# A change to a kernel

A Trainium2 kernel in raw Bass. Each change is traced through the code before it is run; then its result is given, and at the end why.

## The kernel

This version passes the check below. Parts that the changes do not touch are left out, as marked.

~~~python
from contextlib import ExitStack
import concourse.bass as bass
from concourse import mybir
ALU = mybir.AluOpType
ACT = mybir.ActivationFunctionType
AX_X = mybir.AxisListType.X
F32 = mybir.dt.float32
F32R = mybir.dt.float32r
P = 128
BLOCK = 512
LN_EPS = 1e-5
LR = 0.01
WD = 0.01
MAX_ALR = 0.1
ADAM_EPS = 1e-8
def widths(D, E, HF):
    packs = []
    for names in ((("Wk", D), ("Wv", D), ("W1", D), ("Wlr", D), ("blr", 1), ("vectors", 7 + E * HF // D)),
                  (("W2", D), ("W2T", D), ("Wq", D), ("rW", E), ("rb", E), ("b2", D))):
        pack, first = {}, 0
        for name, width in names:
            pack[name] = (first, width)
            first += width
        packs.append((pack, first))
    return packs
def memory_and_experts(nc, x, early, late, fW1, fW2, out):
    B, S, D = x.shape
    E, H, HF = fW1.shape
    N = B * S
    T = N // P
    NB = N // BLOCK
    TB = BLOCK // P
    C = HF // P
    assert D == P and H == P and T == NB * TB
    UB = E * C
    STEPS = NB * E
    PIECES = 4
    GRAD_SCALE = 2.0 * MAX_ALR / D
    x_v = x.rearrange("b s d -> (b s) d").rearrange("(p t) d -> p t d", p=P)
    out_v = out.rearrange("b s d -> (b s) d").rearrange("(p t) d -> p t d", p=P)
    with ExitStack() as ctx:
        def sb(name, shape, dt=F32):
            return ctx.enter_context(nc.sbuf_tensor(name, shape, dt))
        def sem(name):
            return ctx.enter_context(nc.semaphore(name))
        bank = [ctx.enter_context(nc.psum_tensor(f"bank{i}", [P, BLOCK], F32)) for i in range(8)]
# ... lines 47 to 49 left out
        xnT = sb("xnT", [P, N])
        kT = sb("kT", [P, N])
        vT = sb("vT", [P, N])
        sig1 = sb("sig1", [P, N])
        s1 = sb("s1", [P, N])
        h1T = sb("h1T", [P, N])
        sig2 = sb("sig2", [P, N])
        s2 = sb("s2", [P, N])
        alrT = sb("alrT", [P, N])
        qT = sb("qT", [P, N])
        k_tok = sb("k_tok", [P, T, D])
        h1_tok = sb("h1_tok", [P, T, D])
        dz2_tok = kT[:].rearrange("p (t d) -> p t d", d=D)
        dz1_tok = h1T[:].rearrange("p (t d) -> p t d", d=D)
        hvT, dh1T = vT, vT
        dpT = alrT
        u2T, dz2T = sig2, sig2
        d2T = sig2
        u1T, dz1T = sig1, sig1
        d1T = s1
        r_sig1, r_h1T, r_sig2, rT = s1, xnT, s2, vT
        zT = alrT
        zt_tok = h1_tok
        z_hi = sb("z_hi", [P, N], F32R)
        z_lo = sb("z_lo", [P, N], F32R)
        fW_raw = sb("fW_raw", [P, E * HF])
        fW1_hi = sb("fW1_hi", [P, E * HF], F32R)
        fW1_lo = sb("fW1_lo", [P, E * HF], F32R)
# ... lines 78 to 80 left out
        def buffers(*tensors):
            return [tensor[:, i * BLOCK:(i + 1) * BLOCK] for tensor in tensors for i in range(NB)]
        g_buf = buffers(sig1, h1T, k_tok[:].rearrange("p t d -> p (t d)"))
        G_RING = len(g_buf)
# ... lines 85 to 89 left out
        def part(pack, at, name):
            first, width = at[name]
            return pack[:, first:first + width]
        wk_sb, wv_sb, w1_sb, wlr_b, blr_b, cols = (part(early_sb, early_at, n) for n in early_at)
        w2_sb, w2T_sb, wq_sb, rw_sb, rb_b, _ = (part(late_sb, late_at, n) for n in late_at)
        BK, BQ, BV, B1, B2, G, BB, FB1 = range(8)
# ... lines 96 to 114 left out
        early_in, late_in, fw1_in, fw2_in = (sem(n) for n in ("early_in", "late_in", "fw1_in", "fw2_in"))
        out_done = sem("out_done")
        zeroed, ident_ready, half_ready, table_ready, ramp_ready = (sem(n) for n in (
            "zeroed", "ident_ready", "half_ready", "table_ready", "ramp_ready"))
        b2_zeroed, b2_in, fw_hi_done, fw_lo_done = (sem(n) for n in (
            "b2_zeroed", "b2_in", "fw_hi_done", "fw_lo_done"))
        dve_step = sem("dve_step")
        vpe_ready = [sem(f"vpe_ready{i}") for i in range(5)]
        rstd_ready = [sem(f"rstd_ready{i}") for i in range(5)]
        xn_ready, k_mm, kT_ready, v_mm, vT_ready, z1_mm, sig1_ready = (sem(n) for n in (
            "xn_ready", "k_mm", "kT_ready", "v_mm", "vT_ready", "z1_mm", "sig1_ready"))
        s1_done, h1_done, hv_done, alr_mm, alr_ready, z2_mm, sig2_ready, s2_done = (sem(n) for n in (
            "s1_done", "h1_done", "hv_done", "alr_mm", "alr_ready", "z2_mm", "sig2_ready", "s2_done"))
        e_done, u2_done, d2_done, dz2_done, dh1_mm, dh1_done, u1_done, d1_done, dz1_done = (
            sem(n) for n in ("e_done", "u2_done", "d2_done", "dz2_done", "dh1_mm", "dh1_done",
                             "u1_done", "d1_done", "dz1_done"))
        tr_mm, tr_out, q_mm, qT_ready, gw2_mm, gw1_mm, w2n_ready, w1n_ready, bn_ready = (
            sem(n) for n in ("tr_mm", "tr_out", "q_mm", "qT_ready", "gw2_mm", "gw1_mm",
                             "w2n_ready", "w1n_ready", "bn_ready"))
        rz1_mm, rsig1_ready, rh1_done, rz2_mm, rsig2_ready, r_done, r_tr = (sem(n) for n in (
            "rz1_mm", "rsig1_ready", "rh1_done", "rz2_mm", "rsig2_ready", "r_done", "r_tr"))
        x1_ready, zt_ready, zt_tr, zT_ready, zhi_done, zlo_done = (
            sem(n) for n in ("x1_ready", "zt_ready", "zt_tr",
                             "zT_ready", "zhi_done", "zlo_done"))
        lg_mm, lg_shift, ex_ready, w_ready, w_tr, wT_ready = (sem(n) for n in (
            "lg_mm", "lg_shift", "ex_ready", "w_ready", "w_tr", "wT_ready"))
        rs1_done, rs2_done, shift_ready, lg_read, dp_done = (sem(n) for n in (
            "rs1_done", "rs2_done", "shift_ready", "lg_read", "dp_done"))
        h_mm, g_done, y_mm, b2_mm, init_done, acc_done, yn_done = (sem(n) for n in (
            "h_mm", "g_done", "y_mm", "b2_mm", "init_done", "acc_done", "yn_done"))
        WAVE = ["v", "dh1", "dz2", "qa", "z2", "k", "z1", "gw2", "h1", "alr", "dz1", "kp", "qb", "x", "gw1"]
        LAG = {"dh1": -1, "dz2": -1, "z2": 0, "v": 1, "k": 0, "gw2": -1, "z1": 1, "h1": 0,
               "alr": 1, "dz1": -1, "kp": 2, "x": 3, "gw1": -1}
        def wave(w):
            for what in WAVE:
                b = w + LAG.get(what, 0)
                if what == "qa" and w == NB:
                    yield "q", 1
                elif what == "qb" and w >= NB - 1:
                    yield "q", 0 if w < NB else 2
                elif what[0] != "q" and 0 <= b < NB:
                    yield what, b
        TURNS = [("x", 0), ("x", 1), ("x", 2)]
        for w in range(NB + 1):
            TURNS += [step for step in wave(w) if step[0] in ("x", "k", "h1", "dz2", "dz1")]
        PARTS = [(TB * b, TB) for b in range(NB - 1)] + [(T - TB, TB // 2), (T - TB // 2, TB // 2)]
        def part_tiles(q):
            return slice(PARTS[q][0], sum(PARTS[q]))
        def turn(kind, b):
            return TURNS.index((kind, b))
        WARM_UP = 28
        H_BANK, Y_BANK, B2_BANK = (0, 1, 5), (6, 2), 3
        AHEAD = 2
        NORM_R, RESIDUAL, NORM_Z, Y_STATS, Y_NORM, Z_LOW, LOGITS_SHIFT, ROUTE = -2, -1, 0, 1, 2, 2, 4, (5, 6)
        R_TR, Z_TR, LOGITS, EXP, W_TR, B2_TERM = -2, 2, 3, 5, 7, 8
        def due(position, slot):
            b, rest = divmod(slot - position, E)
            return b + 1 if rest == 0 and 0 <= b < NB - 1 else None
        RZ1, RZ2 = (0, 1, 2, 0), (3, 5, 6, 2)
        def tiles(b):
            return range(TB * b, TB * b + TB)
        def cut(tensor, b):
            return tensor[:, b * BLOCK:(b + 1) * BLOCK]
        def tok(tensor, b):
            return tensor[:, TB * b:TB * b + TB, :]
        def col(i):
            return cols[:, i:i + 1]
        def bank3(i):
            return bank[i][:].rearrange("p (t d) -> p t d", d=P)
        block = ctx.enter_context(nc.Block())
        @block.sync
        def _(sp):
            def load_x(b):
                sp.dma_start(tok(x_tok, b), tok(x_v, b)).then_inc(x_in[b], 16)
# ... lines 189 to 194 left out
            sp.dma_start(fW_raw[:].rearrange("p (e f) -> p e f", f=HF),
                         fW1.rearrange("e h f -> h e f")).then_inc(fw1_in, 16)
            sp.dma_start(fW2_sb[:].rearrange("p (e h) -> p e h", h=H),
                         fW2.rearrange("e (c f) h -> f (e c) h", f=P)).then_inc(fw2_in, 16)
# ... lines 199 to 208 left out
        def _(pool):
            pool.memset(ident[:], 0.0).then_inc(zeroed, 1)
            pool.wait_ge(zeroed, 1)
            pool.affine_select(out=ident[:], in_=ident[:], compare_op=ALU.not_equal, fill=1.0, base=0,
                               pattern=[[-1, P]], channel_multiplier=1).then_inc(ident_ready, 1)
            pool.memset(minus_half[:], -0.5).then_inc(half_ready, 1)
            pool.wait_ge(half_ready, 1)
            def rsqrt(ln, b, where=None):
                where = where or slice(TB * b, TB * b + TB)
                pool.wait_ge(vpe_ready[ln], b + 1)
                pool.tensor_tensor(rstd[:, ln, where], vpe[:, ln, where],
                                   minus_half[:, 0:where.stop - where.start],
                                   ALU.pow).then_inc(rstd_ready[ln], 1)
            rsqrt(LX, 0)
            rsqrt(LX, 1)
            rsqrt(LX, 2)
            rsqrt(LX, 3)
            pool.iota(ramp[:], pattern=[[0, TB], [-1, E]], base=E, channel_multiplier=0,
                      allow_small_or_imprecise_dtypes=True).then_inc(ramp_ready, 1)
            pool.memset(b2_diag[:], 0.0).then_inc(b2_zeroed, 1)
            def split_weights(piece):
                if piece == 0:
                    pool.wait_ge(fw1_in, 16)
                s = slice(piece * E * HF // PIECES, (piece + 1) * E * HF // PIECES)
                pool.tensor_scalar(fW1_hi[:, s], fW_raw[:, s], 1.0, 0.0, ALU.mult, ALU.add).then_inc(fw_hi_done, 1)
                pool.wait_ge(fw_hi_done, piece + 1)
                pool.tensor_tensor(fW1_lo[:, s], fW_raw[:, s], fW1_hi[:, s].bitcast(F32),
                                   ALU.subtract).then_inc(fw_lo_done, 1)
            split_weights(0)
            for w in range(NB):
                pool.wait_ge(h1_done, w + 1)
                pool.wait_ge(vT_ready, w + 1)
                pool.tensor_tensor(cut(hvT, w), cut(h1T, w), cut(vT, w), ALU.subtract).then_inc(hv_done, 1)
                if w + 1 < PIECES:
                    split_weights(w + 1)
                pool.wait_ge(u2_done, w + 1)
                pool.tensor_tensor(cut(d2T, w), cut(s2, w), cut(u2T, w), ALU.subtract).then_inc(d2_done, 1)
                pool.wait_ge(u1_done, w + 1)
                pool.tensor_tensor(cut(d1T, w), cut(s1, w), cut(u1T, w), ALU.subtract).then_inc(d1_done, 1)
            rsqrt(LR_, 0)
            rsqrt(LZ, 0)
            rsqrt(L1, 0)
            for slot in range(-AHEAD, STEPS):
                b = due(NORM_R, slot)
                if b:
# ... lines 254 to 264 left out
        def _(pe):
            def mm(out_, lhsT, rhs, start=True, stop=True):
                return pe.matmul(out_, lhsT, rhs, start=start, stop=stop)
            def transposed(kind, b, pieces):
                n = turn(kind, b)
                if n:
                    pe.wait_ge(tr_out, n)
                for i in range(TB):
                    last = pe.transpose(bank[7][:, i * P:(i + 1) * P], pieces(i), ident[:])
                last.then_inc(tr_mm, 1)
            def feature_major_x(b):
                pe.wait_ge(xn_ready, b + 1)
                transposed("x", b, lambda i: xn_tok[:, TB * b + i, :])
            def token_major(kind, source, b, ready):
                pe.wait_ge(ready, b + 1)
                transposed(kind, b, lambda i: source[:, b * BLOCK + i * P:b * BLOCK + (i + 1) * P])
            def k_product(b):
                pe.wait_ge(tr_out, turn("x", b) + 1)
                if b:
                    pe.wait_ge(kT_ready, b)
                mm(bank[1][:], wk_sb, cut(xnT, b)).then_inc(k_mm, 1)
            def q_product(b):
                pe.wait_ge(late_in, 16)
                if b:
                    pe.wait_ge(qT_ready, b)
                else:
                    pe.wait_ge(kT_ready, NB)
                mm(bank[1][:], wq_sb, cut(xnT, b)).then_inc(q_mm, 1)
            def v_product(b):
                if b:
                    pe.wait_ge(alr_ready, b)
                mm(bank[2][:], wv_sb, cut(xnT, b)).then_inc(v_mm, 1)
            def alr_product(b):
                pe.wait_ge(vT_ready, b + 1)
                mm(bank[2][:], wlr_b, cut(xnT, b)).then_inc(alr_mm, 1)
            def z1_product(b):
                pe.wait_ge(kT_ready, b + 1)
                if b:
                    pe.wait_ge(sig1_ready, b)
                    pe.wait_ge(s1_done, b)
                mm(bank[3][:], w1_sb, cut(kT, b)).then_inc(z1_mm, 1)
            def z2_product(b):
                pe.wait_ge(h1_done, b + 1)
                if b == 0:
                    pe.wait_ge(late_in, 16)
                else:
                    pe.wait_ge(sig2_ready, b)
                    pe.wait_ge(s2_done, b)
                mm(bank[5][:], w2_sb, cut(h1T, b)).then_inc(z2_mm, 1)
            def dh1_product(b):
                pe.wait_ge(dz2_done, b + 1)
                if b:
                    pe.wait_ge(dh1_done, b)
                mm(bank[6][:], w2T_sb, cut(dz2T, b)).then_inc(dh1_mm, 1)
            def gradient(into, left, right, b, kind, done):
                pe.wait_ge(tr_out, turn(kind, b) + 1)
                for t in tiles(b):
                    last = mm(into, left[:, t, :], right[:, t, :], start=(t == 0), stop=(t == T - 1))
                if b == NB - 1:
                    last.then_inc(done, 1)
            def keep_clock(scratch, count):
                for _ in range(count):
                    pe.transpose(bank[scratch][:, 0:P], ident[:], ident[:])
            pe.wait_ge(ident_ready, 1)
            keep_clock(6, WARM_UP)
            feature_major_x(0)
            pe.wait_ge(early_in, 16)
            k_product(0)
            feature_major_x(1)
            v_product(0)
            z1_product(0)
            k_product(1)
            alr_product(0)
            feature_major_x(2)
            steps = {
                "dh1": dh1_product, "z2": z2_product, "v": v_product, "z1": z1_product,
                "alr": alr_product, "kp": k_product, "q": q_product, "x": feature_major_x,
# ... lines 342 to 344 left out
                "dz1": lambda b: token_major("dz1", dz1T, b, dz1_done),
                "gw2": lambda b: gradient(bank[0][:, 0:P], h1_tok, dz2_tok, b, "dz2", gw2_mm),
                "gw1": lambda b: gradient(bank[4][:, 0:P], k_tok, dz1_tok, b, "dz1", gw1_mm),
            }
            for w in range(NB + 1):
                for what, b in wave(w):
                    steps[what](b)
            q_product(NB - 1)
            def rz1_product(b):
                if b == 0:
                    pe.wait_ge(w1n_ready, 1)
                pe.wait_ge(qT_ready, NB)
                if b == NB - 1:
                    pe.wait_ge(rs1_done, 1)
                mm(bank[RZ1[b]][:], w1n[:], cut(qT, b)).then_inc(rz1_mm, 1)
            def rz2_product(b):
                pe.wait_ge(rh1_done, b + 1)
                if b == 0:
                    pe.wait_ge(w2n_ready, 1)
                    pe.wait_ge(dh1_done, NB)
                if b == NB - 1:
                    pe.wait_ge(rs1_done, 3)
                mm(bank[RZ2[b]][:], w2n[:], cut(r_h1T, b)).then_inc(rz2_mm, 1)
            def r_transpose(b):
                pe.wait_ge(r_done, b + 1)
                if b:
                    pe.wait_ge(lg_read, b)
                for i in range(TB):
                    last = pe.transpose(bank[4][:, i * P:(i + 1) * P],
                                        rT[:, b * BLOCK + i * P:b * BLOCK + (i + 1) * P], ident[:])
                last.then_inc(r_tr, 1)
            def z_transpose(b):
                pe.wait_ge(zt_ready, b + 1)
                if b:
                    pe.wait_ge(zhi_done, b)
                    pe.wait_ge(wT_ready, b)
                else:
                    pe.wait_ge(dh1_done, NB)
                for i, t in enumerate(tiles(b)):
                    last = pe.transpose(bank[7][:, i * P:(i + 1) * P], zt_tok[:, t, :], ident[:])
                last.then_inc(zt_tr, 1)
            def logits(b):
                pe.wait_ge(zT_ready, b + 1)
                pe.wait_ge(x1_ready, b + 1)
                for i, t in enumerate(tiles(b)):
                    last = mm(bank[4][:, i * E:(i + 1) * E], zT[:, t * P:(t + 1) * P], rw_sb)
                last.then_inc(lg_mm, 1)
            def w_transpose(b):
                pe.wait_ge(w_ready, b + 1)
                pe.wait_ge(zhi_done, b + 1)
                pe.transpose(bank[7][0:TB * E, 0:P], w_tok[:, TB * b:TB * b + TB, :].rearrange("p t e -> p (t e)"),
                             ident[:]).then_inc(w_tr, 1)
            def b2_term(b):
                if b == 0:
                    pe.wait_ge(b2_in, 16 * TB)
                    pe.wait_ge(rs2_done, 1)
                else:
                    pe.wait_ge(init_done, b)
                pe.wait_ge(wT_ready, b + 1)
                mm(bank[B2_BANK][:], wT[:, b * P:(b + 1) * P], b2_diag[:]).then_inc(b2_mm, 1)
            keep_clock(7, 6)
            rz1_product(0)
# ... lines 407 to 418 left out
            logits(0)
            def product3(into, w_hi, w_lo, a_hi, a_lo, start, stop):
                mm(into, w_hi, a_hi, start=start, stop=False)
                mm(into, w_lo, a_hi, start=False, stop=False)
                return mm(into, w_hi, a_lo, start=False, stop=stop)
            def hidden(n):
                j, i = divmod(n, UB)
                s = slice(i * P, (i + 1) * P)
                if i == 0:
                    pe.wait_ge(zhi_done, j + 1)
                    pe.wait_ge(zlo_done, j + 1)
                if n >= len(H_BANK):
                    pe.wait_ge(g_done, n - len(H_BANK) + 1)
                product3(bank[H_BANK[n % len(H_BANK)]][:], fW1_hi[:, s], fW1_lo[:, s], cut(z_hi, j), cut(z_lo, j),
                         True, True).then_inc(h_mm, 1)
            def output(m):
                e = m % E
                into = bank[Y_BANK[m % len(Y_BANK)]]
                pe.wait_ge(g_done, C * m + C)
                if m >= len(Y_BANK):
                    pe.wait_ge(acc_done, m - len(Y_BANK) + 1)
                for i in range(TB):
                    for c in range(C):
                        last = mm(into[:, i * P:(i + 1) * P], g_buf[(C * m + c) % G_RING][:, i * P:(i + 1) * P],
                                  fW2_sb[:, (e * C + c) * H:(e * C + c + 1) * H], start=(c == 0), stop=(c == C - 1))
                last.then_inc(y_mm, 1)
            pe.wait_ge(fw_lo_done, PIECES)
            pe.wait_ge(rs1_done, NB)
            pe.wait_ge(rs2_done, 2)
# ... lines 448 to 470 left out
        def _(act):
            def copy(dst, src, s, **kw):
                act.activation(dst, src, ACT.Identity, **kw).then_inc(s, 1)
            def sigmoid(b, product, source, into, bias, s):
                act.wait_ge(product, b + 1)
                act.activation(cut(into, b), source[:], ACT.Sigmoid, bias=bias).then_inc(s, 1)
            def transposed(kind, b, into):
                n = turn(kind, b)
                act.wait_ge(tr_mm, n + 1)
                act.activation(into, bank3(7), ACT.Identity).then_inc(tr_out, 1)
            def xnT_out(b):
                transposed("x", b, cut(xnT, b).rearrange("p (t d) -> p t d", d=P))
            def kT_out(b):
                act.wait_ge(k_mm, b + 1)
                copy(cut(kT, b), bank[1][:], kT_ready, bias=col(BK))
            def sig1_out(b):
                sigmoid(b, z1_mm, bank[3], sig1, col(B1), sig1_ready)
            def vT_out(b):
                act.wait_ge(v_mm, b + 1)
                copy(cut(vT, b), bank[2][:], vT_ready, bias=col(BV))
            def qT_out(b):
                act.wait_ge(q_mm, b + 1)
                copy(cut(qT, b), bank[1][:], qT_ready, bias=col(BQ))
            def alr_out(b):
                sigmoid(b, alr_mm, bank[2], alrT, blr_b, alr_ready)
            act.wait_ge(half_ready, 1)
            act.activation(gb_tmp[:, 0:1], minus_half[:, 0:1], ACT.Sigmoid).then_inc(table_ready, 1)
            xnT_out(0)
            act.wait_ge(early_in, 16)
            kT_out(0)
            xnT_out(1)
            vT_out(0)
            sig1_out(0)
            kT_out(1)
            alr_out(0)
            xnT_out(2)
            steps = {
                "z2": lambda b: sigmoid(b, z2_mm, bank[5], sig2, col(B2), sig2_ready),
                "v": vT_out, "z1": sig1_out, "alr": alr_out, "kp": kT_out, "q": qT_out, "x": xnT_out,
                "k": lambda b: transposed("k", b, tok(k_tok, b)),
                "h1": lambda b: transposed("h1", b, tok(h1_tok, b)),
                "dz2": lambda b: transposed("dz2", b, tok(dz2_tok, b)),
                "dz1": lambda b: transposed("dz1", b, tok(dz1_tok, b)),
            }
            for w in range(NB + 1):
                for what, b in wave(w):
                    if what in steps:
                        steps[what](b)
            qT_out(NB - 1)
            def rsig1_out(b):
                if b == 0:
                    act.wait_ge(bn_ready, 1)
                    act.wait_ge(dz1_done, NB)
                sigmoid(b, rz1_mm, bank[RZ1[b]], r_sig1, bn[:, 0:1], rsig1_ready)
            def rsig2_out(b):
                sigmoid(b, rz2_mm, bank[RZ2[b]], r_sig2, bn[:, 1:2], rsig2_ready)
            def zT_out(b):
                act.wait_ge(zt_tr, b + 1)
                copy(cut(zT, b), bank[7][:], zT_ready, scale=col(G), bias=col(BB))
                copy(cut(z_hi, b), bank[7][:], zhi_done, scale=col(G), bias=col(BB))
            def exponentials(b):
                act.wait_ge(lg_shift, b + 1)
                act.activation(tok(ex, b), tok(lg, b), ACT.Exp).then_inc(ex_ready, 1)
            def wT_out(b):
                act.wait_ge(w_tr, b + 1)
                copy(wT[:, b * P:(b + 1) * P], bank[7][0:TB * E, 0:P], wT_ready)
            rsig1_out(0)
# ... lines 538 to 546 left out
            def gelu(n):
                act.wait_ge(h_mm, n + 1)
                if n >= G_RING:
                    act.wait_ge(y_mm, (n - G_RING) // C + 1)
                act.activation(g_buf[n % G_RING], bank[H_BANK[n % len(H_BANK)]][:], ACT.Gelu,
                               bias=col(FB1 + n % UB)).then_inc(g_done, 1)
            for slot in range(-AHEAD, STEPS):
                if slot + AHEAD < STEPS:
# ... lines 555 to 565 left out
        def _(dve):
            steps = [0]
            def step(ins):
                ins.then_inc(dve_step, 1)
                steps[0] += 1
                return steps[0]
            def link(ins):
                count = step(ins)
                yield
                dve.wait_ge(dve_step, count)
            def run(*pieces):
                pieces = list(pieces)
                while pieces:
                    pieces = [p for p in pieces if next(p, "end") != "end"]
            def advance(pieces, count):
                for _ in range(count):
                    next(pieces, None)
            def span(b):
                return slice(TB * b, TB * b + TB)
            def statistics(ln, where, source):
                for i, t in enumerate(where):
                    last = dve.bn_stats(stats[:, t, :], source(i, t))
                yield from link(last)
                for t in where:
                    last = dve.bn_aggr(mv[:, ln, t, :], stats[:, t, :])
                yield from link(last)
            def plus_eps(ln, where):
                dve.tensor_scalar(vpe[:, ln, where], mv[:, ln, where, 1], LN_EPS, None,
                                  ALU.add).then_inc(vpe_ready[ln], 1)
            def normalise(ln, b, into, source, scale):
                for t in tiles(b):
                    last = dve.tensor_scalar(into[:, t, :], source[:, t, :], mv[:, ln, t, 0:1],
                                             scale[:, t:t + 1], ALU.subtract, ALU.mult)
                return last
            def x_stats(b):
                dve.wait_ge(x_in[b], 16)
                run(statistics(LX, tiles(b), lambda i, t: x_tok[:, t, :]))
                plus_eps(LX, span(b))
            def x_norm(b):
                dve.wait_ge(rstd_ready[LX], b + 1)
                normalise(LX, b, xn_tok, x_tok, rstd[:, LX, :]).then_inc(xn_ready, 1)
            def layer1(b):
                dve.wait_ge(sig1_ready, b + 1)
                dve.scalar_tensor_tensor(out=cut(s1, b), in0=bank[3][:], scalar=col(B1),
                                         in1=cut(sig1, b), op0=ALU.add, op1=ALU.mult).then_inc(s1_done, 1)
                dve.wait_ge(s1_done, b + 1)
                dve.tensor_tensor(cut(h1T, b), cut(s1, b), cut(kT, b), ALU.add).then_inc(h1_done, 1)
            def layer1_slope(b):
                dve.scalar_tensor_tensor(out=cut(u1T, b), in0=cut(s1, b), scalar=1.0, in1=cut(sig1, b),
                                         op0=ALU.subtract, op1=ALU.mult).then_inc(u1_done, 1)
            def layer2(b):
                dve.wait_ge(sig2_ready, b + 1)
                dve.scalar_tensor_tensor(out=cut(s2, b), in0=bank[5][:], scalar=col(B2),
                                         in1=cut(sig2, b), op0=ALU.add, op1=ALU.mult).then_inc(s2_done, 1)
                dve.wait_ge(s2_done, b + 1)
                dve.scalar_tensor_tensor(out=cut(u2T, b), in0=cut(s2, b), scalar=1.0, in1=cut(sig2, b),
                                         op0=ALU.subtract, op1=ALU.mult).then_inc(u2_done, 1)
                dve.wait_ge(hv_done, b + 1)
                dve.tensor_tensor(cut(hvT, b), cut(s2, b), cut(hvT, b), ALU.add).then_inc(e_done, 1)
                dve.wait_ge(e_done, b + 1)
                dve.wait_ge(alr_ready, b + 1)
                dve.scalar_tensor_tensor(out=cut(dpT, b), in0=cut(hvT, b), scalar=GRAD_SCALE,
                                         in1=cut(alrT, b), op0=ALU.mult, op1=ALU.mult).then_inc(dp_done, 1)
                dve.wait_ge(dp_done, b + 1)
                dve.wait_ge(d2_done, b + 1)
                dve.scalar_tensor_tensor(out=cut(dz2T, b), in0=cut(dpT, b), scalar=1.0, in1=cut(d2T, b),
                                         op0=ALU.mult, op1=ALU.mult,
                                         accum_out=gb[:, 1, b:b + 1]).then_inc(dz2_done, 1)
            def layer1_back(b):
                dve.wait_ge(dh1_mm, b + 1)
                dve.tensor_tensor(cut(dh1T, b), bank[6][:], cut(dpT, b), ALU.add).then_inc(dh1_done, 1)
                dve.wait_ge(dh1_done, b + 1)
                dve.wait_ge(d1_done, b + 1)
                dve.scalar_tensor_tensor(out=cut(dz1T, b), in0=cut(dh1T, b), scalar=1.0, in1=cut(d1T, b),
                                         op0=ALU.mult, op1=ALU.mult,
                                         accum_out=gb[:, 0, b:b + 1]).then_inc(dz1_done, 1)
            def adam(new, old, g, tmp, rcp, ready):
                yield from link(dve.tensor_scalar(tmp, g, -1.0, ADAM_EPS, ALU.mult, ALU.add))
                yield from link(dve.scalar_tensor_tensor(out=tmp, in0=g, scalar=ADAM_EPS, in1=tmp, op0=ALU.add,
                                              op1=ALU.max))
                yield from link(dve.reciprocal(rcp, tmp))
                yield from link(dve.scalar_tensor_tensor(out=tmp, in0=g, scalar=-LR, in1=rcp, op0=ALU.mult, op1=ALU.mult))
                last = dve.scalar_tensor_tensor(out=new, in0=old, scalar=1.0 - LR * WD, in1=tmp,
                                                op0=ALU.mult, op1=ALU.add)
                last.then_inc(ready, 1)
            x_stats(0)
            x_stats(1)
            x_norm(0)
            x_stats(2)
            x_norm(1)
            x_stats(3)
            x_norm(2)
            dve.wait_ge(early_in, 16)
            x_norm(3)
            for w in range(NB + 1):
                if w < NB:
                    layer1(w)
                if w:
                    layer1_back(w - 1)
                if w < NB:
                    layer1_slope(w)
                    layer2(w)
            dve.wait_ge(late_in, 16)
            dve.wait_ge(gw2_mm, 1)
            run(adam(w2n[:], w2_sb, bank[0][:, 0:P], adam_tmp[:, 0, :], adam_tmp[:, 1, :], w2n_ready))
            dve.wait_ge(dz1_done, NB)
            run(link(dve.tensor_reduce(gbs[:], gb[:], AX_X, ALU.add)))
            dve.wait_ge(w2n_ready, 1)
# ... lines 674 to 677 left out
            def retrieve1(b):
                dve.wait_ge(rsig1_ready, b + 1)
                dve.scalar_tensor_tensor(out=cut(r_sig1, b), in0=bank[RZ1[b]][:], scalar=bn[:, 0:1],
                                         in1=cut(r_sig1, b), op0=ALU.add, op1=ALU.mult).then_inc(rs1_done, 1)
                dve.wait_ge(rs1_done, b + 1)
                dve.wait_ge(qT_ready, b + 1)
                dve.tensor_tensor(cut(r_h1T, b), cut(r_sig1, b), cut(qT, b), ALU.add).then_inc(rh1_done, 1)
            def retrieve2(b):
                dve.wait_ge(rsig2_ready, b + 1)
                dve.scalar_tensor_tensor(out=cut(r_sig2, b), in0=bank[RZ2[b]][:], scalar=bn[:, 1:2],
                                         in1=cut(r_sig2, b), op0=ALU.add, op1=ALU.mult).then_inc(rs2_done, 1)
                dve.wait_ge(rs2_done, b + 1)
                dve.tensor_tensor(cut(rT, b), cut(r_sig2, b), cut(r_h1T, b), ALU.add).then_inc(r_done, 1)
            def norm_r(b):
                dve.wait_ge(r_tr, b + 1)
                yield from statistics(LR_, tiles(b), lambda i, t: bank[4][:, i * P:(i + 1) * P])
                plus_eps(LR_, span(b))
            def residual(b):
                dve.wait_ge(rstd_ready[LR_], b + 1)
                for i, t in enumerate(tiles(b)):
                    last = dve.scalar_tensor_tensor(out=x1_tok[:, t, :], in0=bank[4][:, i * P:(i + 1) * P],
                                                    scalar=rstd[:, LR_, t:t + 1], in1=x_tok[:, t, :],
                                                    op0=ALU.mult, op1=ALU.add)
                last.then_inc(x1_ready, 1)
                dve.tensor_tensor(shift[:, 0, span(b)], mv[:, LR_, span(b), 0], rstd[:, LR_, span(b)],
                                  ALU.mult).then_inc(shift_ready, 1)
                yield
                dve.wait_ge(x1_ready, b + 1)
                yield from statistics(L1, tiles(b), lambda i, t: x1_tok[:, t, :])
                dve.tensor_scalar(vpe[:, LZ, span(b)], mv[:, L1, span(b), 1], 1.0 + LN_EPS, LN_EPS * LN_EPS,
                                  ALU.mult, ALU.add).then_inc(vpe_ready[LZ], 1)
                plus_eps(L1, span(b))
            def norm_z(b):
                dve.wait_ge(rstd_ready[LZ], b + 1)
                normalise(L1, b, zt_tok, x1_tok, rstd[:, LZ, :]).then_inc(zt_ready, 1)
            def z_low(b):
                dve.wait_ge(zhi_done, b + 1)
                dve.tensor_tensor(cut(z_lo, b), cut(zT, b), cut(z_hi, b).bitcast(F32),
                                  ALU.subtract).then_inc(zlo_done, 1)
            def wide(v):
                return v.unsqueeze(2).to_broadcast([P, TB, E])
            def small(i, b):
                return red[:, i, span(b)]
            MX, SM, RS, M1, F1, M2, F2, DN = range(8)
            def shift_logits(b):
                if b == 0:
                    dve.wait_ge(ramp_ready, 1)
                dve.wait_ge(lg_mm, b + 1)
                dve.tensor_tensor(tok(lg, b), bank[4][:, 0:TB * E].rearrange("p (t e) -> p t e", e=E),
                                  rb_b.unsqueeze(1).to_broadcast([P, TB, E]), ALU.add).then_inc(lg_read, 1)
                yield
                dve.wait_ge(lg_read, b + 1)
                yield from link(dve.tensor_reduce(small(MX, b), tok(lg, b), AX_X, ALU.max))
                dve.tensor_tensor(tok(lg, b), tok(lg, b), wide(small(MX, b)),
                                  ALU.subtract).then_inc(lg_shift, 1)
            def route(b):
                e, p, q, first, second = (tok(v, b) for v in (ex, pr, eq, oh1, oh2))
                total, inverse, top, rank, top2, denom = (small(v, b) for v in (SM, RS, M1, F1, M2, DN))
                done = {}
                def chain(ins):
                    done["chain"] = step(ins)
                def side(make, *operands, **kw):
                    if "side" in done:
                        dve.wait_ge(dve_step, done["side"])
                    done["side"] = step(make(*operands, **kw))
                def chained():
                    yield
                    dve.wait_ge(dve_step, done["chain"])
# ... lines 746 to 779 left out
                dve.wait_ge(dve_step, done["side"])
                dve.tensor_tensor(tok(w_tok, b), p, first, ALU.mult).then_inc(w_ready, 1)
            def start_sum(j):
                dve.wait_ge(b2_mm, j + 1)
                dve.wait_ge(rstd_ready[L1], j + 1)
                for i, t in enumerate(tiles(j)):
                    last = dve.scalar_tensor_tensor(out=y_tok[:, t, :], in0=x1_tok[:, t, :],
                                                    scalar=rstd[:, L1, t:t + 1],
                                                    in1=bank[B2_BANK][:, i * P:(i + 1) * P],
                                                    op0=ALU.mult, op1=ALU.add)
                last.then_inc(init_done, 1)
            def add_expert(m):
                j, e = divmod(m, E)
# ... lines 793 to 804 left out
            def y_stats(q):
                first, count = PARTS[q]
                dve.wait_ge(acc_done, (first // TB + 1) * E)
                yield from statistics(LY, range(first, first + count), lambda i, t: y_tok[:, t, :])
                plus_eps(LY, part_tiles(q))
# ... lines 810 to 864 left out
_OUTS = [((8, 256, 128), 'float32')]
def kernel(**inputs):
# ... lines 867 to 871 left out
    E, D, HF = a["ffn_W1"].shape
# ... lines 873 to 885 left out
    for name, value in (("x", a["attn_x"]), ("early", early), ("late", late), ("fW1", a["ffn_W1"]),
# ... lines 887 to 889 left out
        args.append(nc.dram_tensor(f"in_{name}_dram", value.shape, _mybir.dt.from_np(value.dtype),
                                   kind="ExternalInput").ap())
    for i, (shape, dtype) in enumerate(_OUTS):
        dt = _mybir.dt.from_np(_np.dtype(dtype))
        args.append(nc.dram_tensor(f"out_{i}_dram", shape, dt, kind="ExternalOutput").ap())
# ... lines 895 to 898 left out
~~~

## The check

Each version is built for the chip and then run in the instruction-level simulator with its race detector on. The run must end, and the outputs must be finite and agree with the reference within bounds. A version can fail by a data race, a semaphore race, a deadlock, NaN or inf, wrong values, a read of memory that it has not written, or a refusal by the build. The simulator fills memory that was never written with NaN and refuses most reads of bytes that still belong to an earlier tile.

## Change 1, to the kernel above

~~~diff
--- before.py
+++ after.py
@@ -61,12 +61,12 @@
         h1_tok = sb("h1_tok", [P, T, D])
         dz2_tok = kT[:].rearrange("p (t d) -> p t d", d=D)
         dz1_tok = h1T[:].rearrange("p (t d) -> p t d", d=D)
-        hvT, dh1T = vT, vT
+        hvT, eT, dh1T = vT, vT, vT
         dpT = alrT
-        u2T, dz2T = sig2, sig2
-        d2T = sig2
-        u1T, dz1T = sig1, sig1
-        d1T = s1
+        dz2T, dz1T = sig2, sig1
+        NSIG_RING = 2
+        nsig1 = sb("nsig1", [P, NSIG_RING * BLOCK])
+        nsig2 = sb("nsig2", [P, NSIG_RING * BLOCK])
         r_sig1, r_h1T, r_sig2, rT = s1, xnT, s2, vT
         zT = alrT
         zt_tok = h1_tok
@@ -121,13 +121,12 @@
         dve_step = sem("dve_step")
         vpe_ready = [sem(f"vpe_ready{i}") for i in range(5)]
         rstd_ready = [sem(f"rstd_ready{i}") for i in range(5)]
-        xn_ready, k_mm, kT_ready, v_mm, vT_ready, z1_mm, sig1_ready = (sem(n) for n in (
-            "xn_ready", "k_mm", "kT_ready", "v_mm", "vT_ready", "z1_mm", "sig1_ready"))
-        s1_done, h1_done, hv_done, alr_mm, alr_ready, z2_mm, sig2_ready, s2_done = (sem(n) for n in (
-            "s1_done", "h1_done", "hv_done", "alr_mm", "alr_ready", "z2_mm", "sig2_ready", "s2_done"))
-        e_done, u2_done, d2_done, dz2_done, dh1_mm, dh1_done, u1_done, d1_done, dz1_done = (
-            sem(n) for n in ("e_done", "u2_done", "d2_done", "dz2_done", "dh1_mm", "dh1_done",
-                             "u1_done", "d1_done", "dz1_done"))
+        xn_ready, k_mm, kT_ready, v_mm, z1_mm, sig1_ready, nsig1_ready = (sem(n) for n in (
+            "xn_ready", "k_mm", "kT_ready", "v_mm", "z1_mm", "sig1_ready", "nsig1_ready"))
+        s1_done, h1_done, hv_done, alr_mm, alr_ready, z2_mm, sig2_ready, nsig2_ready, s2_done = (sem(n) for n in (
+            "s1_done", "h1_done", "hv_done", "alr_mm", "alr_ready", "z2_mm", "sig2_ready", "nsig2_ready", "s2_done"))
+        e_done, m2_done, dz2_done, dh1_mm, dh1_done, m1_done, dz1_done = (
+            sem(n) for n in ("e_done", "m2_done", "dz2_done", "dh1_mm", "dh1_done", "m1_done", "dz1_done"))
         tr_mm, tr_out, q_mm, qT_ready, gw2_mm, gw1_mm, w2n_ready, w1n_ready, bn_ready = (
             sem(n) for n in ("tr_mm", "tr_out", "q_mm", "qT_ready", "gw2_mm", "gw1_mm",
                              "w2n_ready", "w1n_ready", "bn_ready"))
@@ -142,17 +141,18 @@
             "rs1_done", "rs2_done", "shift_ready", "lg_read", "dp_done"))
         h_mm, g_done, y_mm, b2_mm, init_done, acc_done, yn_done = (sem(n) for n in (
             "h_mm", "g_done", "y_mm", "b2_mm", "init_done", "acc_done", "yn_done"))
-        WAVE = ["v", "dh1", "dz2", "qa", "z2", "k", "z1", "gw2", "h1", "alr", "dz1", "kp", "qb", "x", "gw1"]
-        LAG = {"dh1": -1, "dz2": -1, "z2": 0, "v": 1, "k": 0, "gw2": -1, "z1": 1, "h1": 0,
-               "alr": 1, "dz1": -1, "kp": 2, "x": 3, "gw1": -1}
+        WAVE = ["dh1", "dz2", "z2", "h1", "z1", "dz1", "gw2", "k", "gw1", "v", "alr", "x", "kp", "fw"]
+        LAG = {"dh1": -1, "dz2": -1, "z2": 0, "h1": 0, "z1": 1, "dz1": -1, "gw2": -1, "k": 0, "gw1": -1,
+               "v": 1, "alr": 1, "x": 3, "kp": 2, "fw": 0}
         def wave(w):
+            if w == NB:
+                last = NB - 1
+                yield from (("dh1", last), ("dz2", last), ("q", 0), ("gw2", last), ("dz1", last), ("q", 1),
+                            ("gw1", last), ("q", 2), ("q", 3))
+                return
             for what in WAVE:
-                b = w + LAG.get(what, 0)
-                if what == "qa" and w == NB:
-                    yield "q", 1
-                elif what == "qb" and w >= NB - 1:
-                    yield "q", 0 if w < NB else 2
-                elif what[0] != "q" and 0 <= b < NB:
+                b = w + LAG[what]
+                if 0 <= b < NB:
                     yield what, b
         TURNS = [("x", 0), ("x", 1), ("x", 2)]
         for w in range(NB + 1):
@@ -226,25 +226,6 @@
             pool.iota(ramp[:], pattern=[[0, TB], [-1, E]], base=E, channel_multiplier=0,
                       allow_small_or_imprecise_dtypes=True).then_inc(ramp_ready, 1)
             pool.memset(b2_diag[:], 0.0).then_inc(b2_zeroed, 1)
-            def split_weights(piece):
-                if piece == 0:
-                    pool.wait_ge(fw1_in, 16)
-                s = slice(piece * E * HF // PIECES, (piece + 1) * E * HF // PIECES)
-                pool.tensor_scalar(fW1_hi[:, s], fW_raw[:, s], 1.0, 0.0, ALU.mult, ALU.add).then_inc(fw_hi_done, 1)
-                pool.wait_ge(fw_hi_done, piece + 1)
-                pool.tensor_tensor(fW1_lo[:, s], fW_raw[:, s], fW1_hi[:, s].bitcast(F32),
-                                   ALU.subtract).then_inc(fw_lo_done, 1)
-            split_weights(0)
-            for w in range(NB):
-                pool.wait_ge(h1_done, w + 1)
-                pool.wait_ge(vT_ready, w + 1)
-                pool.tensor_tensor(cut(hvT, w), cut(h1T, w), cut(vT, w), ALU.subtract).then_inc(hv_done, 1)
-                if w + 1 < PIECES:
-                    split_weights(w + 1)
-                pool.wait_ge(u2_done, w + 1)
-                pool.tensor_tensor(cut(d2T, w), cut(s2, w), cut(u2T, w), ALU.subtract).then_inc(d2_done, 1)
-                pool.wait_ge(u1_done, w + 1)
-                pool.tensor_tensor(cut(d1T, w), cut(s1, w), cut(u1T, w), ALU.subtract).then_inc(d1_done, 1)
             rsqrt(LR_, 0)
             rsqrt(LZ, 0)
             rsqrt(L1, 0)
@@ -282,21 +263,25 @@
                 pe.wait_ge(tr_out, turn("x", b) + 1)
                 if b:
                     pe.wait_ge(kT_ready, b)
+                if b >= 2:
+                    pe.wait_ge(alr_ready, b)
                 mm(bank[1][:], wk_sb, cut(xnT, b)).then_inc(k_mm, 1)
             def q_product(b):
                 pe.wait_ge(late_in, 16)
                 if b:
                     pe.wait_ge(qT_ready, b)
                 else:
-                    pe.wait_ge(kT_ready, NB)
+                    pe.wait_ge(alr_ready, NB)
                 mm(bank[1][:], wq_sb, cut(xnT, b)).then_inc(q_mm, 1)
             def v_product(b):
                 if b:
-                    pe.wait_ge(alr_ready, b)
+                    pe.wait_ge(hv_done, b)
                 mm(bank[2][:], wv_sb, cut(xnT, b)).then_inc(v_mm, 1)
             def alr_product(b):
-                pe.wait_ge(vT_ready, b + 1)
-                mm(bank[2][:], wlr_b, cut(xnT, b)).then_inc(alr_mm, 1)
+                pe.wait_ge(kT_ready, max(b + 1, 2))
+                if b:
+                    pe.wait_ge(alr_ready, b)
+                mm(bank[1][:], wlr_b, cut(xnT, b)).then_inc(alr_mm, 1)
             def z1_product(b):
                 pe.wait_ge(kT_ready, b + 1)
                 if b:
@@ -331,8 +316,8 @@
             pe.wait_ge(early_in, 16)
             k_product(0)
             feature_major_x(1)
+            z1_product(0)
             v_product(0)
-            z1_product(0)
             k_product(1)
             alr_product(0)
             feature_major_x(2)
@@ -348,12 +333,14 @@
             }
             for w in range(NB + 1):
                 for what, b in wave(w):
-                    steps[what](b)
-            q_product(NB - 1)
+                    if what in steps:
+                        steps[what](b)
             def rz1_product(b):
                 if b == 0:
                     pe.wait_ge(w1n_ready, 1)
-                pe.wait_ge(qT_ready, NB)
+                pe.wait_ge(qT_ready, b + 1)
+                if b == 2:
+                    pe.wait_ge(hv_done, NB)
                 if b == NB - 1:
                     pe.wait_ge(rs1_done, 1)
                 mm(bank[RZ1[b]][:], w1n[:], cut(qT, b)).then_inc(rz1_mm, 1)
@@ -474,6 +461,13 @@
             def sigmoid(b, product, source, into, bias, s):
                 act.wait_ge(product, b + 1)
                 act.activation(cut(into, b), source[:], ACT.Sigmoid, bias=bias).then_inc(s, 1)
+            def one_less(b, sig, into, ready, read, s):
+                slot = b % NSIG_RING
+                act.wait_ge(ready, b + 1)
+                if b >= NSIG_RING:
+                    act.wait_ge(read, b - NSIG_RING + 1)
+                act.activation(into[:, slot * BLOCK:(slot + 1) * BLOCK], cut(sig, b), ACT.Identity,
+                               scale=-1.0, bias=1.0).then_inc(s, 1)
             def transposed(kind, b, into):
                 n = turn(kind, b)
                 act.wait_ge(tr_mm, n + 1)
@@ -485,28 +479,33 @@
                 copy(cut(kT, b), bank[1][:], kT_ready, bias=col(BK))
             def sig1_out(b):
                 sigmoid(b, z1_mm, bank[3], sig1, col(B1), sig1_ready)
-            def vT_out(b):
-                act.wait_ge(v_mm, b + 1)
-                copy(cut(vT, b), bank[2][:], vT_ready, bias=col(BV))
+                one_less(b, sig1, nsig1, sig1_ready, dz1_done, nsig1_ready)
+            def sig2_out(b):
+                sigmoid(b, z2_mm, bank[5], sig2, col(B2), sig2_ready)
+                one_less(b, sig2, nsig2, sig2_ready, dz2_done, nsig2_ready)
+            def fw1_high(piece):
+                if piece == 0:
+                    act.wait_ge(fw1_in, 16)
+                s = slice(piece * E * HF // PIECES, (piece + 1) * E * HF // PIECES)
+                copy(fW1_hi[:, s], fW_raw[:, s], fw_hi_done)
             def qT_out(b):
                 act.wait_ge(q_mm, b + 1)
                 copy(cut(qT, b), bank[1][:], qT_ready, bias=col(BQ))
             def alr_out(b):
-                sigmoid(b, alr_mm, bank[2], alrT, blr_b, alr_ready)
+                sigmoid(b, alr_mm, bank[1], alrT, blr_b, alr_ready)
             act.wait_ge(half_ready, 1)
             act.activation(gb_tmp[:, 0:1], minus_half[:, 0:1], ACT.Sigmoid).then_inc(table_ready, 1)
             xnT_out(0)
             act.wait_ge(early_in, 16)
             kT_out(0)
             xnT_out(1)
-            vT_out(0)
             sig1_out(0)
             kT_out(1)
             alr_out(0)
             xnT_out(2)
             steps = {
-                "z2": lambda b: sigmoid(b, z2_mm, bank[5], sig2, col(B2), sig2_ready),
-                "v": vT_out, "z1": sig1_out, "alr": alr_out, "kp": kT_out, "q": qT_out, "x": xnT_out,
+                "z2": sig2_out, "z1": sig1_out, "alr": alr_out, "kp": kT_out, "q": qT_out, "x": xnT_out,
+                "fw": fw1_high,
                 "k": lambda b: transposed("k", b, tok(k_tok, b)),
                 "h1": lambda b: transposed("h1", b, tok(h1_tok, b)),
                 "dz2": lambda b: transposed("dz2", b, tok(dz2_tok, b)),
@@ -516,7 +515,6 @@
                 for what, b in wave(w):
                     if what in steps:
                         steps[what](b)
-            qT_out(NB - 1)
             def rsig1_out(b):
                 if b == 0:
                     act.wait_ge(bn_ready, 1)
@@ -610,34 +608,49 @@
                                          in1=cut(sig1, b), op0=ALU.add, op1=ALU.mult).then_inc(s1_done, 1)
                 dve.wait_ge(s1_done, b + 1)
                 dve.tensor_tensor(cut(h1T, b), cut(s1, b), cut(kT, b), ALU.add).then_inc(h1_done, 1)
+            def ring(tensor, b):
+                slot = b % NSIG_RING
+                return tensor[:, slot * BLOCK:(slot + 1) * BLOCK]
             def layer1_slope(b):
-                dve.scalar_tensor_tensor(out=cut(u1T, b), in0=cut(s1, b), scalar=1.0, in1=cut(sig1, b),
-                                         op0=ALU.subtract, op1=ALU.mult).then_inc(u1_done, 1)
+                dve.wait_ge(nsig1_ready, b + 1)
+                dve.scalar_tensor_tensor(out=ring(nsig1, b), in0=cut(s1, b), scalar=1.0, in1=ring(nsig1, b),
+                                         op0=ALU.subtract, op1=ALU.mult).then_inc(m1_done, 1)
+            def target(b):
+                dve.wait_ge(v_mm, b + 1)
+                dve.wait_ge(h1_done, b + 1)
+                dve.scalar_tensor_tensor(out=cut(hvT, b), in0=bank[2][:], scalar=col(BV), in1=cut(h1T, b),
+                                         op0=ALU.add, op1=ALU.subtract).then_inc(hv_done, 1)
             def layer2(b):
                 dve.wait_ge(sig2_ready, b + 1)
                 dve.scalar_tensor_tensor(out=cut(s2, b), in0=bank[5][:], scalar=col(B2),
                                          in1=cut(sig2, b), op0=ALU.add, op1=ALU.mult).then_inc(s2_done, 1)
                 dve.wait_ge(s2_done, b + 1)
-                dve.scalar_tensor_tensor(out=cut(u2T, b), in0=cut(s2, b), scalar=1.0, in1=cut(sig2, b),
-                                         op0=ALU.subtract, op1=ALU.mult).then_inc(u2_done, 1)
                 dve.wait_ge(hv_done, b + 1)
-                dve.tensor_tensor(cut(hvT, b), cut(s2, b), cut(hvT, b), ALU.add).then_inc(e_done, 1)
+                dve.tensor_tensor(cut(eT, b), cut(hvT, b), cut(s2, b), ALU.subtract).then_inc(e_done, 1)
+                dve.wait_ge(nsig2_ready, b + 1)
+                dve.scalar_tensor_tensor(out=ring(nsig2, b), in0=cut(s2, b), scalar=1.0, in1=ring(nsig2, b),
+                                         op0=ALU.subtract, op1=ALU.mult).then_inc(m2_done, 1)
                 dve.wait_ge(e_done, b + 1)
                 dve.wait_ge(alr_ready, b + 1)
-                dve.scalar_tensor_tensor(out=cut(dpT, b), in0=cut(hvT, b), scalar=GRAD_SCALE,
+                dve.scalar_tensor_tensor(out=cut(dpT, b), in0=cut(eT, b), scalar=-GRAD_SCALE,
                                          in1=cut(alrT, b), op0=ALU.mult, op1=ALU.mult).then_inc(dp_done, 1)
                 dve.wait_ge(dp_done, b + 1)
-                dve.wait_ge(d2_done, b + 1)
-                dve.scalar_tensor_tensor(out=cut(dz2T, b), in0=cut(dpT, b), scalar=1.0, in1=cut(d2T, b),
-                                         op0=ALU.mult, op1=ALU.mult,
+                dve.wait_ge(m2_done, b + 1)
+                dve.scalar_tensor_tensor(out=cut(dz2T, b), in0=ring(nsig2, b), scalar=1.0, in1=cut(dpT, b),
+                                         op0=ALU.add, op1=ALU.mult,
                                          accum_out=gb[:, 1, b:b + 1]).then_inc(dz2_done, 1)
+            def fw1_low(piece):
+                dve.wait_ge(fw_hi_done, piece + 1)
+                s = slice(piece * E * HF // PIECES, (piece + 1) * E * HF // PIECES)
+                dve.tensor_tensor(fW1_lo[:, s], fW_raw[:, s], fW1_hi[:, s].bitcast(F32),
+                                  ALU.subtract).then_inc(fw_lo_done, 1)
             def layer1_back(b):
                 dve.wait_ge(dh1_mm, b + 1)
                 dve.tensor_tensor(cut(dh1T, b), bank[6][:], cut(dpT, b), ALU.add).then_inc(dh1_done, 1)
                 dve.wait_ge(dh1_done, b + 1)
-                dve.wait_ge(d1_done, b + 1)
-                dve.scalar_tensor_tensor(out=cut(dz1T, b), in0=cut(dh1T, b), scalar=1.0, in1=cut(d1T, b),
-                                         op0=ALU.mult, op1=ALU.mult,
+                dve.wait_ge(m1_done, b + 1)
+                dve.scalar_tensor_tensor(out=cut(dz1T, b), in0=ring(nsig1, b), scalar=1.0, in1=cut(dh1T, b),
+                                         op0=ALU.add, op1=ALU.mult,
                                          accum_out=gb[:, 0, b:b + 1]).then_inc(dz1_done, 1)
             def adam(new, old, g, tmp, rcp, ready):
                 yield from link(dve.tensor_scalar(tmp, g, -1.0, ADAM_EPS, ALU.mult, ALU.add))
@@ -656,14 +669,19 @@
             x_stats(3)
             x_norm(2)
             dve.wait_ge(early_in, 16)
-            x_norm(3)
             for w in range(NB + 1):
                 if w < NB:
                     layer1(w)
                 if w:
                     layer1_back(w - 1)
+                else:
+                    x_norm(NB - 1)
                 if w < NB:
+                    target(w)
                     layer1_slope(w)
+                if w:
+                    fw1_low(w - 1)
+                if w < NB:
                     layer2(w)
             dve.wait_ge(late_in, 16)
             dve.wait_ge(gw2_mm, 1)
~~~

### Trace

1. The diff, hunk by hunk.
 - Buffers: `eT` aliases `vT`; `u1T/u2T/d1T/d2T` go; `nsig1` and `nsig2` are added, two slots of 512 columns each.
 - Semaphores: `vT_ready`, `u*_done` and `d*_done` go; `nsig*_ready` and `m*_done` come.
 - `WAVE`/`LAG`/`wave`: new order, with all four q products in wave NB.
 - Pool: `split_weights` and the hv/d2/d1 loop are removed.
 - PE: `alr_product` moves from bank 2 to bank 1; the k, q and v waits change; z1(0) goes before v(0).
 - PE: steps are filtered; `rz1_product` waits `qT_ready` b+1 instead of NB, plus `hv_done` NB at b == 2.
 - ACT: `one_less`, `sig2_out` and `fw1_high` are added; `vT_out` is removed; alr reads bank 1; the trailing `qT_out(NB-1)` is removed.
 - DVE: `target`, ring slopes, sign changes, `fw1_low`, a later `x_norm(3)`.

2. Shapes. The output (8,256,128) gives N=2048, T=16, NB=4, TB=4. The rings add 2 x 4 KiB = 8 KiB per partition. E and HF are not printed, so no total can be formed.

3. Waves by hand.
 - w=0: z2 0, h1 0, z1 1, k 0, v 1, alr 1, x 3, kp 2, fw 0.
 - w=1: dh1 0, dz2 0, z2 1, h1 1, z1 2, dz1 0, gw2 0, k 1, gw1 0, v 2, alr 2, kp 3, fw 1.
 - w=3: dh1 2, dz2 2, z2 3, h1 3, dz1 2, gw2 2, k 3, gw1 2, fw 3.
 - w=4: dh1 3, dz2 3, q0, gw2 3, dz1 3, q1, gw1 3, q2, q3.
 `TURNS` comes from the same generator, so bank 7 turns agree on PE and ACT. gw2(b) needs h1_tok, whose turn precedes dz2(b); gw1(b) needs k_tok, whose turn precedes dz1(b). q3 is in wave 4, so dropping both trailing calls loses nothing.

4. Can bank 1 be overwritten before it is read during the waves? PE order is k0, k1, alr0, alr1, k2, alr2, k3, alr3, q0 to q3. alr0 waits `kT_ready` 2; alr1 waits `alr_ready` 1; k2 waits `alr_ready` 2; alr2 waits `kT_ready` 3; k3 waits `alr_ready` 3; alr3 waits `kT_ready` 4; q0 waits `alr_ready` 4; q1 to q3 wait `qT_ready` 1 to 3. Each writer follows the preceding reader.

5. Bank 2 now holds v only. v(b) waits `hv_done` b, raised by `target(b-1)`, the only reader. xnT(b) is ready for v(b), because k(b) earlier on PE waited for its x turn.

6. Do the nsig rings collide? Block 2 uses slot 0. ACT waits `dz1_done` 1, raised by the instruction that read slot 0 for block 0; nsig2 waits `dz2_done` 1 likewise. Block 3 waits for 2. DVE waits `nsig1_ready` b+1 before its in-place slope, so ACT's read of sig1 is done before dz1T overwrites it. `m1_done` and `m2_done` cover the same-engine read after write.

7. Could the ring waits deadlock? sig1_out(2) in ACT wave 1 needs dz1_done 1, from `layer1_back(0)` in DVE wave 1. That needs dh1_mm 1, which needs dz2_done 1 from DVE wave 0. The preceding layer1(1) needs sig1_ready 2 from ACT wave 0. The chain moves backwards only. `x_norm(3)` follows layer1(0), which needs only block 0; x(3) comes late in wave 0 on PE. fw1_low(w-1) needs fw(w-1), last in ACT wave w-1; for w=4 that is fw(3) after dz1 2, which layer1_back(2) in DVE wave 3 satisfies. No cycle appears.

8. Arithmetic. (s-1)(1-sig)+1 = s - s·sig + sig, the old d. hv = v + BV - h1 and e = hv - s2 is the negated old e; `-GRAD_SCALE` restores the sign.

9. Weights. ACT writes `fW1_hi` as F32R, as `z_hi` is written, and DVE writes `fW1_lo` after `fw_hi_done`. Four pieces match four waves, and PE waits `fw_lo_done` PIECES. The Trainium skill's ScalarE page allows immediate scale and bias, so 1.0 and -1.0 are legal operands there. `target` has one PSUM tensor input, within the VectorE rule.

10. Aliases after Pool's loop is gone: dz2_tok overwrites kT(b) after z1(b), k(b) and the h1 add; dz1_tok overwrites h1T(b) after z2(b), the h1 transpose and `target(b)`. Both follow through dz2_done or dz1_done and PE order.

11. The relaxed wait in `rz1_product`. RZ1 = (0, 1, 2, 0), so rz1(1) writes bank 1. The last user of bank 1 is q3: PE writes it after `qT_ready` 3, and ACT's `qT_out(3)` reads `bank[1][:]` after q_mm 4, raising `qT_ready` to 4. The old `pe.wait_ge(qT_ready, NB)` demanded 4. Now rz1(1) demands 2, already true when q3 was issued. Does something else order the read before the write?

12. rz1(0) waits `w1n_ready`. The w1 update needs gw1, and gw1(3) is issued before q2 and q3, so that chain runs over DVE and does not include qT_out(3). Lines 674 to 677 are not printed; no printed wait there concerns q3. `hv_done` NB applies only to b == 2. An ordering would exist if rz2(0) came before rz1(1): rh1_done 1 needs rsig1_ready 1, issued by ACT after qT_out(3). The calls after `rz1_product(0)` are in lines 407 to 418 and not printed. The helper itself carries nothing protecting bank 1, and the pipelined order would put rz1(1) directly behind rz1(0).

13. In that order PE writes all of bank 1 while ACT may still read q3's product, the same bank and quadrants. The Trainium skill's PSUM page states that such a TensorE write against a ScalarE access is not arbitrated and must be guarded by a semaphore. Bank 2 got the replacement guard at b == 2; bank 1 got none. Bank 0 is covered through w1n_ready following the w2 update on DVE, and bank 3 by rh1_done.

14. Weighing. Waves, rings, signs and weight split close. The open place is rz1(1) on bank 1 against qT_out(3), unordered by any printed line; no wait orders it. The remaining doubts are the unprinted call order and the space total. The forecast is a data race on PSUM bank 1.

Verdict before the run: it fails with a data race (chance of passing: 36 in 100).

### Result

The version failed with a data race.

~~~text
PsumBankConflict: PSUM bank conflict (core 0): Activation READ(bank1) and the earlier PE WRITE(bank1) both use PSUM bank 1, partitions 0-31, and nothing orders them: the earlier instruction is PE instruction #184 and engine Activation is only synchronized with PE instructions through #168.
Prior Instruction I-421 :  PE Matmult wait:S[qT_ready]>=2 out=[dt.float32@bank1_set:[[512, 128], [1, 512]]] in=[dt.float32@qT_set+512:[[2048, 128], [1, 512]], dt.float32@w1n_set:[[128, 128], [1, 128]]] start_tensor_calc=True stop_tensor_calc=True tile_size=(128, 128) tile_position=(0, 0)  update:S[rz1_mm]++1
Current Instruction I-1282 : ACT Activation wait:S[q_mm]>=4 out=[dt.float32@qT_set+1536:[[2048, 128], [1, 512]]] in=[dt.float32@bank1_set:[[512, 128], [1, 512]], dt.float32@early_sb_set+514:[[536, 128], [1, 1]], 1, 0] func=ActivationFunctionType.Identity  update:S[qT_ready]++1
~~~

## Trying a fix

Steps 11 to 13 found it: PE I-421 is `rz1_product(1)`, writing bank1 after `qT_ready` >= 2, and Activation I-1282 is `qT_out(3)`, reading bank1 after `q_mm` >= 4. The write to bank 1 needs `qT_ready` at NB; other blocks keep b + 1.

~~~diff
--- before.py
+++ after.py
@@ -339,5 +339,5 @@
                 if b == 0:
                     pe.wait_ge(w1n_ready, 1)
-                pe.wait_ge(qT_ready, b + 1)
+                pe.wait_ge(qT_ready, NB if b == 1 else b + 1)
                 if b == 2:
                     pe.wait_ge(hv_done, NB)
~~~

The fourth `qT_ready` increment comes from the last reader of bank 1, so the write now follows it. No deadlock is added: `q_product(3)` and `qT_out(3)` stand before the retrieval on their engines and need nothing from it. Banks 0, 2, 3, 5 and 6 show guards for their first retrieval writes. The remaining risk is a fault after this point, in left-out lines or in the output values; it weighs little. Chance of passing: 88 in 100.

The patched version passed the check.

The pass confirms that the wait cures the fault on bank 1 and that nothing hidden behind it fails the check; the patched version was not run on a chip. The wait asks for no more than bank 1 needs, but PE runs its products in order, so whatever stands behind `rz1_product(1)` there is held with it. The guard that the try counts for bank 0 is `w1n_ready`, whose increment stands in left-out lines. Moving `rz1_product(1)` to another bank in `RZ1` would be a second place, with that bank's users to recount.

## Why change 1 failed

The Trainium skill's PSUM page gives the rule: a TensorE write and a ScalarE read of one bank and quadrant are not arbitrated, raise an error when they overlap, and mostly give the reader wrong data. Before the change, the wait for `NB` at every block protected bank 1. A write wholly before the read would destroy the last q product, so the output on a chip can be wrong (not run).

The trace in hindsight. The forecast was right, and steps 11 to 13 decided it. The bank 1 sequence of step 4, the wave lists of step 3, the 8 KiB of rings in step 2, and the algebra and sign of step 8 hold on a recount. Step 12 left open the call order after `rz1_product(0)` and the w1 update, which rest on unprinted lines; the message settles that nothing among them orders the pair. The space doubt of step 2 is settled too, since the version was built and reached the race detector. The pass of the patched version closes the deadlock question of step 7 for the simulator.

To carry over. When a wait for all blocks is relaxed to a per-block count, check the output bank as well as the input slice: the old full count may also have ordered the last reader of a PSUM bank that a later product reuses.
